# First version of a raw-Bass kernel for the whole two-layer LoRA/MoE block, on five hand-synchronised engine streams

A Trainium2 kernel in raw Bass, reviewed for correctness before it was run.

## The reference

~~~python
import numpy as np
import jax
import jax.numpy as jnp
def _softmax(x, axis=-1):
    return jax.nn.softmax(x, axis=axis)
def _gelu(x):
    return jax.nn.gelu(x, approximate=True)
def _silu(x):
    return jax.nn.silu(x)
def _sigmoid(x):
    return jax.nn.sigmoid(x)
def _layernorm(x, axis=-1, eps=1e-05):
    m = jnp.mean(x, axis=axis, keepdims=True)
    v = jnp.var(x, axis=axis, keepdims=True)
    return (x - m) / jnp.sqrt(v + eps)
def _scatter_add(tgt, idx, src, axis=0):
    return tgt.at[idx].add(src)
def _segment_sum(src, seg, n):
    return jax.ops.segment_sum(src, seg, n)
kernel_name = 'mk_adaln_ffn_d2_seqx_r8_fbfce9'
def setup_inputs(seed: int=0):
    np.random.seed(seed)
    _w = jnp.asarray
    def _rec_inputs():
        import jax
        import jax.numpy as jnp
        _rk = jax.random.key(seed)
        x = -0.000125 + 0.9999 * jax.random.normal(jax.random.fold_in(_rk, 1), (32, 32, 512), jnp.float32)
        _lenS = 32 - jax.random.randint(jax.random.fold_in(_rk, 7), (32,), 0, max(1, 32 // 4) + 1, jnp.int32)
        _lenS2 = 32 - jax.random.randint(jax.random.fold_in(_rk, 8), (32,), 0, max(1, 32 // 4) + 1, jnp.int32)
        itok_B_3_7 = jax.random.randint(jax.random.fold_in(_rk, 11), (32,), 3, 8, jnp.int32)
        itok_B_0_7 = jax.random.randint(jax.random.fold_in(_rk, 12), (32,), 0, 8, jnp.int32)
        return (x, itok_B_3_7, itok_B_0_7)
    x, itok_B_3_7, itok_B_0_7 = _rec_inputs()
    def _L0_cond_setup():
        import jax, jax.numpy as jnp
        import numpy as np
        RANK = 16
        ALPHA = 16.0
        SCALING = ALPHA / RANK
        N_ADAPTERS = 8
        IN_F = 512
        OUT_F = 512
        BATCH = 4
        SEQ = 256
        key = jax.random.key(seed)
        kx, ka, kb, ki = jax.random.split(key, 4)
        x = jax.random.normal(kx, (BATCH, SEQ, IN_F), dtype=jnp.float32)
        A = jax.random.normal(ka, (N_ADAPTERS, OUT_F, RANK), dtype=jnp.float32) * 0.02
        B = jax.random.normal(kb, (N_ADAPTERS, RANK, IN_F), dtype=jnp.float32) * 0.02
        adapter_ids = jax.random.randint(ki, (BATCH,), 0, N_ADAPTERS, dtype=jnp.int32)
        return {'x': x, 'A': A, 'B': B, 'adapter_ids': adapter_ids}
    _L0_cond_all = _L0_cond_setup()
    _L0_cond_in = {k: v for k, v in _L0_cond_all.items() if k in ('A', 'B')}
    del _L0_cond_all
    def _L0_ffn_setup():
        import jax, jax.numpy as jnp
        import numpy as np
        R = 16
        NUM_EXPERTS = 8
        TOP_K = 2
        LORA_ALPHA = 32
        SCALING = LORA_ALPHA / R
        key = jax.random.key(seed)
        ks = jax.random.split(key, 6)
        d_in, d_out = (512, 512)
        x = jax.random.normal(ks[0], (4, 256, d_in), dtype=jnp.float32)
        W_base = jax.random.normal(ks[1], (d_out, d_in), dtype=jnp.float32) * 0.02
        b_base = jax.random.normal(ks[2], (d_out,), dtype=jnp.float32) * 0.02
        W_router = jax.random.normal(ks[3], (NUM_EXPERTS, d_in), dtype=jnp.float32) * 0.01
        A = jax.random.normal(ks[4], (NUM_EXPERTS, R, d_in), dtype=jnp.float32) * 0.02
        B = jax.random.normal(ks[5], (NUM_EXPERTS, d_out, R), dtype=jnp.float32) * 0.02
        return {'x': x, 'W_base': W_base, 'b_base': b_base, 'W_router': W_router, 'A': A, 'B': B}
    _L0_ffn_all = _L0_ffn_setup()
    _L0_ffn_in = {k: v for k, v in _L0_ffn_all.items() if k in ('W_base', 'b_base', 'W_router', 'A', 'B')}
    del _L0_ffn_all
    def _L1_cond_setup():
        import jax, jax.numpy as jnp
        import numpy as np
        TOP_K = 2
        LANG_BIAS = 5.0
        SCALING = 32.0 / 16.0
        LANGUAGE_PAD_ID = -1
        key = jax.random.key(seed)
        ks = jax.random.split(key, 6)
        B, T, D, O, E, R = (4, 256, 512, 512, 8, 16)
        x = jax.random.normal(ks[0], (B, T, D), dtype=jnp.float32)
        language_ids = jax.random.randint(ks[1], (B,), 0, E).astype(jnp.int64)
        W = jax.random.normal(ks[2], (O, D), dtype=jnp.float32) * (1.0 / np.sqrt(D))
        Wr = jax.random.normal(ks[3], (E, D), dtype=jnp.float32) * (1.0 / np.sqrt(D))
        A = jax.random.normal(ks[4], (E, R, D), dtype=jnp.float32) * (1.0 / np.sqrt(D))
        Bm = jax.random.normal(ks[5], (O, R), dtype=jnp.float32) * 0.0
        Bm = jnp.broadcast_to(Bm, (E, O, R)) + jax.random.normal(ks[5], (E, O, R), dtype=jnp.float32) * 0.02
        return {'x': x, 'language_ids': language_ids, 'W': W, 'Wr': Wr, 'A': A, 'B': Bm}
    _L1_cond_all = _L1_cond_setup()
    _L1_cond_in = {k: v for k, v in _L1_cond_all.items() if k in ('W', 'Wr', 'A', 'B')}
    del _L1_cond_all
    def _L1_ffn_setup():
        import jax, jax.numpy as jnp
        import numpy as np
        LORA_R = 16
        SCALE = 16.0 / np.sqrt(16.0)
        NUM_EXPERTS = 4
        TOP_K = 2
        IN_F = 512
        OUT_F = 512
        key = jax.random.key(seed)
        k_x, k_a, k_b, k_r = jax.random.split(key, 4)
        x = jax.random.normal(k_x, (2, 256, IN_F), dtype=jnp.float32)
        A = jax.random.normal(k_a, (NUM_EXPERTS, LORA_R, IN_F), dtype=jnp.float32) * (1.0 / np.sqrt(IN_F))
        B = jax.random.normal(k_b, (NUM_EXPERTS, OUT_F, LORA_R), dtype=jnp.float32) * 0.02
        Wr = jax.random.normal(k_r, (NUM_EXPERTS, IN_F), dtype=jnp.float32) * 0.02
        return {'x': x, 'A': A, 'B': B, 'Wr': Wr}
    _L1_ffn_all = _L1_ffn_setup()
    _L1_ffn_in = {k: v for k, v in _L1_ffn_all.items() if k in ('A', 'B', 'Wr')}
    del _L1_ffn_all
    return {'x': x, 'itok_B_3_7': itok_B_3_7, 'itok_B_0_7': itok_B_0_7, 'L0_cond_A': _L0_cond_in['A'], 'L0_cond_B': _L0_cond_in['B'], 'L0_ffn_W_base': _L0_ffn_in['W_base'], 'L0_ffn_b_base': _L0_ffn_in['b_base'], 'L0_ffn_W_router': _L0_ffn_in['W_router'], 'L0_ffn_A': _L0_ffn_in['A'], 'L0_ffn_B': _L0_ffn_in['B'], 'L1_cond_W': _L1_cond_in['W'], 'L1_cond_Wr': _L1_cond_in['Wr'], 'L1_cond_A': _L1_cond_in['A'], 'L1_cond_B': _L1_cond_in['B'], 'L1_ffn_A': _L1_ffn_in['A'], 'L1_ffn_B': _L1_ffn_in['B'], 'L1_ffn_Wr': _L1_ffn_in['Wr']}
def reference(x, itok_B_3_7, itok_B_0_7, L0_cond_A, L0_cond_B, L0_ffn_W_base, L0_ffn_b_base, L0_ffn_W_router, L0_ffn_A, L0_ffn_B, L1_cond_W, L1_cond_Wr, L1_cond_A, L1_cond_B, L1_ffn_A, L1_ffn_B, L1_ffn_Wr):
    import jax
    import jax.numpy as jnp
    def _L0_cond_ref(x, A, B, adapter_ids):
        import jax, jax.numpy as jnp
        import numpy as np
        RANK = 16
        ALPHA = 16.0
        SCALING = ALPHA / RANK
        N_ADAPTERS = 8
        IN_F = 512
        OUT_F = 512
        BATCH = 4
        SEQ = 256
        B_sel = B[adapter_ids]
        A_sel = A[adapter_ids]
        Bx = jnp.einsum('bni,bri->bnr', x, B_sel)
        out = jnp.einsum('bnr,bor->bno', Bx, A_sel)
        return out * SCALING
    def _L0_ffn_ref(x, W_base, b_base, W_router, A, B):
        import jax, jax.numpy as jnp
        import numpy as np
        R = 16
        NUM_EXPERTS = 8
        TOP_K = 2
        LORA_ALPHA = 32
        SCALING = LORA_ALPHA / R
        orig_shape = x.shape
        d_in = x.shape[-1]
        x_flat = x.reshape(-1, d_in)
        logits = x_flat @ W_router.T
        probs = jax.nn.softmax(logits, axis=-1)
        topk_probs, topk_idx = jax.lax.top_k(probs, TOP_K)
        topk_probs = topk_probs / jnp.sum(topk_probs, axis=-1, keepdims=True)
        onehot = jax.nn.one_hot(topk_idx, NUM_EXPERTS, dtype=x.dtype)
        combine = jnp.einsum('nk,nke->ne', topk_probs, onehot)
        h = jnp.einsum('nd,erd->ner', x_flat, A)
        hw = h * combine[:, :, None]
        expert_out = jnp.einsum('ner,eor->no', hw, B) * SCALING
        base_out = x_flat @ W_base.T + b_base
        out = base_out + expert_out
        return out.reshape(*orig_shape[:-1], W_base.shape[0])
    def _L1_cond_ref(x, language_ids, W, Wr, A, B):
        import jax, jax.numpy as jnp
        import numpy as np
        TOP_K = 2
        LANG_BIAS = 5.0
        SCALING = 32.0 / 16.0
        LANGUAGE_PAD_ID = -1
        base = jnp.einsum('btd,od->bto', x, W)
        E = Wr.shape[0]
        logits = jnp.einsum('btd,ed->bte', x.astype(jnp.float32), Wr.astype(jnp.float32))
        expert_targets = language_ids
        valid = expert_targets >= 0
        tgt = jnp.where(valid, expert_targets, 0)
        bias = jax.nn.one_hot(tgt, E, dtype=logits.dtype) * LANG_BIAS
        bias = jnp.where(valid[:, None], bias, 0.0)
        logits = logits + bias[:, None, :]
        topw, topi = jax.lax.top_k(logits, TOP_K)
        weights = jax.nn.softmax(topw, axis=-1)
        gates = jnp.sum(jax.nn.one_hot(topi, E, dtype=weights.dtype) * weights[..., None], axis=-2)
        gates = gates.astype(x.dtype)
        h = jnp.einsum('btd,erd->bter', x, A)
        lora_out = jnp.einsum('bter,bte,eor->bto', h, gates, B)
        return base + SCALING * lora_out
    def _L1_ffn_ref(x, A, B, Wr):
        import jax, jax.numpy as jnp
        import numpy as np
        LORA_R = 16
        SCALE = 16.0 / np.sqrt(16.0)
        NUM_EXPERTS = 4
        TOP_K = 2
        IN_F = 512
        OUT_F = 512
        orig_shape = x.shape
        flat = x.reshape(-1, orig_shape[-1])
        logits = flat @ Wr.T
        topk_vals, topk_idx = jax.lax.top_k(logits, TOP_K)
        T = flat.shape[0]
        neg_inf = jnp.finfo(logits.dtype).min
        sparse = jnp.full_like(logits, neg_inf)
        rows = jnp.arange(T)[:, None]
        sparse = sparse.at[rows, topk_idx].set(topk_vals)
        gates = jax.nn.softmax(sparse, axis=-1)
        mid = jnp.einsum('tf,erf->ter', flat, A)
        all_deltas = jnp.einsum('ter,eor->teo', mid, B) * SCALE
        delta = jnp.sum(gates[:, :, None] * all_deltas, axis=1)
        return delta.reshape(*orig_shape[:-1], -1)
    x = x + _L0_ffn_ref(_L0_cond_ref(x, L0_cond_A, L0_cond_B, itok_B_3_7), L0_ffn_W_base, L0_ffn_b_base, L0_ffn_W_router, L0_ffn_A, L0_ffn_B)
    x = x + _L1_ffn_ref(_L1_cond_ref(x, itok_B_0_7, L1_cond_W, L1_cond_Wr, L1_cond_A, L1_cond_B), L1_ffn_A, L1_ffn_B, L1_ffn_Wr)
    return x
_drawn_inputs = setup_inputs
def setup_inputs(seed=0):
    import zlib
    import numpy as np
    out = dict(_drawn_inputs(seed))
    spreads = {}
    factors = {'L0_ffn_W_router': 8.0, 'L0_ffn_A': 7.113, 'L0_ffn_B': 8.0, 'L1_cond_Wr': 3.156}
    for name, (base, spread) in spreads.items():
        noise = np.random.default_rng([zlib.crc32(name.encode()), seed]).standard_normal(out[name].shape)
        drawn = base * np.exp(spread * noise) if base else spread * noise
        out[name] = jnp.asarray(drawn.astype(out[name].dtype))
    for name, factor in factors.items():
        out[name] = (out[name] * factor).astype(out[name].dtype)
    return out
~~~

## The kernel

A first version; none has passed the check yet.

The kernel computes both layers on one core by folding the linear stages together. Adapter selection becomes a 0/1 mask on H, the layer-0 FFN weights are pre-multiplied by the adapter output matrix into M1, and the layer-1 FFN input weights are pre-multiplied by the layer-1 base and LoRA weights into Q and c1BP. Top-2 routing uses a rank count that breaks ties as top_k does, followed by a masked exp and a normalisation. Two groups of 512 tokens are pipelined over eight PSUM banks, with TensorE doing transposes and matmuls, ScalarE and VectorE emptying the banks, and hand-counted semaphores ordering everything.

~~~python
from contextlib import ExitStack
import concourse.bass as bass
from concourse import mybir
P = 128
F32 = mybir.dt.float32
I32 = mybir.dt.int32
ALU = mybir.AluOpType
ACT = mybir.ActivationFunctionType
AX_X = mybir.AxisListType.X
L0_SCALE = 32.0 / 16.0
L1_SCALE = 32.0 / 16.0
FFN_SCALE = 16.0 / 16.0 ** 0.5
LANG_BIAS = 5.0
TOP_K = 2.0
def adaln_ffn_two_layers(nc, x, ids0, ids1, c0A, c0B, f0W, f0b, f0Wr, f0A, f0B, c1W, c1Wr, c1A, c1B, f1A, f1B, f1Wr, out):
    NB, S, D = x.shape
    N = NB * S
    TILES = N // P
    GROUPS = 2
    T = TILES // GROUPS
    GT = T * P
    C = D // P
    E, R = c0B.shape[0], c0B.shape[1]
    ER = E * R
    E4 = f1A.shape[0]
    ER4 = E4 * R
    NPP = ER4 + E4
    NM1 = D + ER + E
    N0 = ER + E
    NQ = ER + E + NPP
    GB = GT // S
    TPB = 2
    assert ER == P and D == 4 * P and TPB * NQ <= 512 and T == 2 * TPB
    with ExitStack() as ctx:
        def sb(name, shape, dt=F32):
            return ctx.enter_context(nc.sbuf_tensor(name, shape, dt))
        def bank(name):
            return ctx.enter_context(nc.psum_tensor(name, [P, 512], F32))
        def sem(name):
            return ctx.enter_context(nc.semaphore(name))
        x_sb = sb("x_sb", [P, TILES, D])
        c0B_sb = sb("c0B_sb", [P, D])
        c0A_sb = sb("c0A_sb", [P, E, C, R])
        f0W_sb = sb("f0W_sb", [P, C, D])
        f0A_sb = sb("f0A_sb", [P, D])
        f0Wr_sb = sb("f0Wr_sb", [E, D])
        f0b_sb = sb("f0b_sb", [C, P])
        f0B_sb = sb("f0B_sb", [P, E, C, R])
        c1W_sb = sb("c1W_sb", [P, C, D])
        c1Wr_sb = sb("c1Wr_sb", [E, D])
        c1A_sb = sb("c1A_sb", [P, D])
        c1B_sb = sb("c1B_sb", [P, E, C, R])
        pp_sb = sb("pp_sb", [NPP, D])
        f1B_sb = sb("f1B_sb", [P, E4, C, R])
        ids0_i = sb("ids0_i", [P, NB], I32)
        ids1_i = sb("ids1_i", [NB, 1], I32)
        c0A_er = sb("c0A_er", [P, C, E, R])
        f0B_er = sb("f0B_er", [P, C, E, R])
        c1B_er = sb("c1B_er", [P, C, E, R])
        f1B_er = sb("f1B_er", [P, C, E4, R])
        ident = sb("ident", [P, P])
        batch_of_token = sb("batch_of_token", [P, NB, S])
        part_i = sb("part_i", [P, 1], I32)
        part_f = sb("part_f", [P, 1])
        expert_i = sb("expert_i", [P, E], I32)
        expert_f = sb("expert_f", [P, E])
        lower8 = sb("lower8", [P, E, E])
        ids0_f = sb("ids0_f", [P, NB])
        ids1_f = sb("ids1_f", [NB, 1])
        below = sb("below", [P, NB])
        mask0 = sb("mask0", [P, NB])
        lang_bias = sb("lang_bias", [P, E])
        c0BT = sb("c0BT", [P, C, ER])
        f0T = sb("f0T", [P, C, NM1])
        M1 = sb("M1", [P, NM1])
        f0BT = sb("f0BT", [P, D])
        bcol = sb("bcol", [P, C])
        ppT = sb("ppT", [P, C, NPP])
        Q = sb("Q", [P, C, NQ])
        c1BP = sb("c1BP", [P, NPP])
        f1BT = sb("f1BT", [ER4, D])
        xT = sb("xT", [P, C, N])
        H = sb("H", [P, N])
        logits = sb("logits", [P, T, E])
        top = sb("top", [P, T])
        shifted = sb("shifted", [P, T, E])
        expd = sb("expd", [P, T, E])
        cmp = sb("cmp", [P, T, E, E])
        before = sb("before", [P, T, E, E])
        terms8 = sb("terms8", [P, T, E, E + 1])
        terms4 = sb("terms4", [P, T, E4, E4 + 1])
        rank = sb("rank", [P, T, E])
        picked = sb("picked", [P, T, E])
        total = sb("total", [P, T])
        inv = sb("inv", [P, T])
        gates = sb("gates", [P, T, E])
        gated = [sb(f"gated{g}", [P, T, ER]) for g in range(GROUPS)]
        gatedT = [sb(f"gatedT{g}", [P, GT]) for g in range(GROUPS)]
        out_sb = sb("out_sb", [P, TILES, D])
        tA, tD, w0, w1 = bank("tA"), bank("tD"), bank("w0"), bank("w1")
        cbank = [bank(f"c{i}") for i in range(2 * GROUPS)]
        wide = [w0, w1]
        ld = {k: sem("ld_" + k) for k in ("c0B", "x0", "x1", "x2", "x3", "xg1", "c0A", "f0W", "f0A", "small", "ids",
                                          "f0B", "c1W", "c1A", "c1B", "f1B", "pp")}
        consts_made = sem("consts_made")
        repacked = sem("repacked")
        pool_step = sem("pool_step")
        setup_step = sem("setup_step")
        lang_ready = sem("lang_ready")
        forA = sem("forA")
        emptiedA = sem("emptiedA")
        forD = sem("forD")
        emptiedD = sem("emptiedD")
        h0_done = sem("h0_done")
        H_ready = sem("H_ready")
        m1_done = sem("m1_done")
        M1_wide_ready = sem("M1_wide_ready")
        M1_small_ready = sem("M1_small_ready")
        log0_done = sem("log0_done")
        qp_done = sem("qp_done")
        qp_ready = sem("qp_ready")
        bp_done = sem("bp_done")
        bp_ready = sem("bp_ready")
        shifted_ready = sem("shifted_ready")
        exp_ready = sem("exp_ready")
        gated_ready = sem("gated_ready")
        gatedT_ready = sem("gatedT_ready")
        x1T_done = sem("x1T_done")
        x1T_ready = sem("x1T_ready")
        log1_done = sem("log1_done")
        mid_done = sem("mid_done")
        y_done = sem("y_done")
        y_out = sem("y_out")
        stored = sem("stored")
        dve_step = sem("dve_step")
        x_tok = x.rearrange("b s d -> (b s) d").rearrange("(i p) d -> p i d", p=P)
        out_tok = out.rearrange("b s d -> (b s) d").rearrange("(i p) d -> p i d", p=P)
        def er_rows(w):
            return w.rearrange("e r d -> (e r) d")
        def four_rows(w):
            return w.rearrange("e (p j) r -> p e (j r)", j=C)
        def o4(ap):
            return ap.rearrange("q (p j) -> q j p", j=C)
        ident_v = ident[:, :]
        block = ctx.enter_context(nc.Block())
        @block.sync
        def _(sp):
            sp.dma_start(c0B_sb[:, :], er_rows(c0B)).then_inc(ld["c0B"], 16)
            for i in range(T):
                sp.dma_start(x_sb[:, i, :], x_tok[:, i, :]).then_inc(ld[f"x{i}"], 16)
            sp.dma_start(c0A_sb[:, :, :, :].rearrange("p e j r -> p e (j r)"), four_rows(c0A)).then_inc(ld["c0A"], 16)
            sp.dma_start(x_sb[:, T:TILES, :], x_tok[:, T:TILES, :]).then_inc(ld["xg1"], 16)
            sp.dma_start(f0B_sb[:, :, :, :].rearrange("p e j r -> p e (j r)"), four_rows(f0B)).then_inc(ld["f0B"], 16)
            sp.dma_start(c1W_sb[:, :, :], c1W.rearrange("(p j) d -> p j d", j=C)).then_inc(ld["c1W"], 16)
            sp.dma_start(c1B_sb[:, :, :, :].rearrange("p e j r -> p e (j r)"), four_rows(c1B)).then_inc(ld["c1B"], 16)
            sp.dma_start(f1B_sb[:, :, :, :].rearrange("p e j r -> p e (j r)"), four_rows(f1B)).then_inc(ld["f1B"], 16)
            for i in range(TILES):
                sp.wait_ge(y_out, i + 1)
                sp.dma_start(out_tok[:, i, :], out_sb[:, i, :]).then_inc(stored, 16)
            sp.wait_ge(stored, 16 * TILES)
        @block.gpsimd
        def _(pool):
            nc.gpsimd.memset(ident[:, :], 0.0).then_inc(pool_step, 1)
            pool.wait_ge(pool_step, 1)
            nc.gpsimd.affine_select(out=ident[:, :], in_=ident[:, :], compare_op=ALU.not_equal, fill=1.0, base=0,
                                    pattern=[[-1, P]], channel_multiplier=1).then_inc(consts_made, 1)
            nc.gpsimd.iota(part_i[:, :], pattern=[[0, 1]], base=0, channel_multiplier=1).then_inc(consts_made, 1)
            nc.gpsimd.iota(expert_i[:, :], pattern=[[1, E]], base=0, channel_multiplier=0).then_inc(consts_made, 1)
            nc.gpsimd.memset(lower8[:, :, :], 1.0).then_inc(pool_step, 1)
            pool.wait_ge(pool_step, 2)
            nc.gpsimd.affine_select(out=lower8[:, :, :], in_=lower8[:, :, :], compare_op=ALU.is_gt, fill=0.0, base=0,
                                    pattern=[[1, E], [-1, E]], channel_multiplier=0).then_inc(consts_made, 1)
            for e in range(E):
                nc.gpsimd.memset(terms8[:, :, e, E:E + 1], float(E - 1 - e))
            for e in range(E4):
                last = nc.gpsimd.memset(terms4[:, :, e, E4:E4 + 1], float(E4 - 1 - e))
            last.then_inc(consts_made, 1)
            nc.gpsimd.memset(batch_of_token[:, :, :], 0.0).then_inc(pool_step, 1)
            pool.wait_ge(pool_step, 3)
            nc.gpsimd.affine_select(out=batch_of_token[:, :, :], in_=batch_of_token[:, :, :], compare_op=ALU.not_equal,
                                    fill=1.0, base=0, pattern=[[-1, NB], [0, S]],
                                    channel_multiplier=1).then_inc(consts_made, 1)
            for k, src, dst in (("c0A", c0A_sb, c0A_er), ("f0B", f0B_sb, f0B_er), ("c1B", c1B_sb, c1B_er),
                                ("f1B", f1B_sb, f1B_er)):
                pool.wait_ge(ld[k], 16)
                nc.gpsimd.tensor_copy(dst[:, :, :, :], src[:, :, :, :].rearrange("p e j r -> p j e r")).then_inc(repacked, 1)
        @block.scalar
        def _(act):
            act.dma_start(ids0_i[:, :], ids0.rearrange("(a b) -> a b", a=1).to_broadcast([P, NB])).then_inc(ld["ids"], 16)
            act.dma_start(ids1_i[:, :], ids1.rearrange("(b a) -> b a", a=1)).then_inc(ld["ids"], 16)
            act.dma_start(f0W_sb[:, :, :], f0W.rearrange("(k p) d -> p k d", p=P)).then_inc(ld["f0W"], 16)
            act.dma_start(f0A_sb[:, :], er_rows(f0A)).then_inc(ld["f0A"], 16)
            act.dma_start(f0Wr_sb[:, :], f0Wr).then_inc(ld["small"], 16)
            act.dma_start(c1Wr_sb[:, :], c1Wr).then_inc(ld["small"], 16)
            act.dma_start(f0b_sb[:, :], f0b.rearrange("(c p) -> c p", p=P)).then_inc(ld["small"], 16)
            act.dma_start(pp_sb[0:ER4, :], er_rows(f1A)).then_inc(ld["pp"], 16)
            act.dma_start(pp_sb[ER4:NPP, :], f1Wr).then_inc(ld["pp"], 16)
            act.dma_start(c1A_sb[:, :], er_rows(c1A)).then_inc(ld["c1A"], 16)
            seen = [0]
            def filled():
                seen[0] += 1
                act.wait_ge(forA, seen[0])
            def exps(n, e):
                act.wait_ge(shifted_ready, n)
                nc.scalar.activation(expd[:, :, 0:e], shifted[:, :, 0:e], ACT.Exp).then_inc(exp_ready, 1)
            def tview(cols, n):
                return tA[:, 0:cols * n].rearrange("p (c n) -> p c n", n=n)
            def x_tile(i):
                filled()
                nc.scalar.copy(xT[:, :, i * P:(i + 1) * P], tview(C, P)).then_inc(emptiedA, 1)
            def gated_T(g, rows):
                filled()
                nc.scalar.copy(gatedT[g][0:rows, :], tA[0:rows, :]).then_inc(emptiedA, 1)
            filled()
            nc.scalar.copy(c0BT[:, :, :], tview(C, ER)).then_inc(emptiedA, 1)
            x_tile(1)
            x_tile(3)
            for j in (1, 3):
                filled()
                nc.scalar.copy(f0T[:, j, 0:D], tA[:, :]).then_inc(emptiedA, 1)
            filled()
            nc.scalar.copy(f0T[:, :, D + ER:NM1], tview(C, E))
            nc.scalar.copy(Q[:, :, ER:ER + E], tA[:, C * E:2 * C * E].rearrange("p (c n) -> p c n", n=E))
            nc.scalar.copy(bcol[:, :], tA[:, 2 * C * E:2 * C * E + C])
            at = 2 * C * E + C
            nc.scalar.copy(ppT[:, :, :], tA[:, at:at + C * NPP].rearrange("p (c n) -> p c n", n=NPP)).then_inc(emptiedA, 1)
            act.wait_ge(m1_done, 1)
            nc.scalar.copy(M1[:, D:NM1], cbank[3][:, 0:N0]).then_inc(M1_small_ready, 1)
            x_tile(5)
            x_tile(7)
            filled()
            nc.scalar.copy(Q[:, :, 0:ER], tview(C, ER)).then_inc(emptiedA, 1)
            exps(1, E)
            filled()
            nc.scalar.activation(o4(f0BT[:, :]), tview(C, P), ACT.Copy, scale=L0_SCALE).then_inc(emptiedA, 1)
            filled()
            nc.scalar.activation(o4(f1BT[:, :]), tA[0:ER4, :].rearrange("p (c n) -> p c n", n=P), ACT.Copy,
                                 scale=FFN_SCALE).then_inc(emptiedA, 1)
            gated_T(0, ER)
            act.wait_ge(qp_done, 1)
            nc.scalar.copy(Q[:, :, ER + E:NQ], w1[:, 0:C * NPP].rearrange("p (c n) -> p c n", n=NPP)).then_inc(qp_ready, 1)
            act.wait_ge(bp_done, 1)
            nc.scalar.activation(c1BP[:, :], w0[:, 0:NPP], ACT.Copy, scale=L1_SCALE).then_inc(bp_ready, 1)
            exps(2, E)
            gated_T(1, ER)
            exps(3, E)
            gated_T(0, ER)
            exps(4, E4)
            gated_T(0, ER4)
            exps(5, E)
            def emit(i):
                act.wait_ge(y_done, i + 1)
                nc.scalar.copy(out_sb[:, i, :], wide[i % 2][:, :]).then_inc(y_out, 1)
            for i in range(T):
                emit(i)
            gated_T(1, ER)
            exps(6, E4)
            gated_T(1, ER4)
            for i in range(T, TILES):
                emit(i)
        @block.vector
        def _(dve):
            steps = [0]
            def step(ins):
                steps[0] += 1
                ins.then_inc(dve_step, 1)
                dve.wait_ge(dve_step, steps[0])
            seen = [0]
            def filled():
                seen[0] += 1
                dve.wait_ge(forD, seen[0])
            def x_tile(i):
                filled()
                nc.vector.tensor_copy(xT[:, :, i * P:(i + 1) * P],
                                      tD[:, :].rearrange("p (c n) -> p c n", n=P)).then_inc(emptiedD, 1)
            nc.vector.memset(lang_bias[:, :], 0.0).then_inc(setup_step, 1)
            dve.wait_ge(consts_made, 3)
            dve.wait_ge(ld["ids"], 32)
            nc.vector.tensor_copy(part_f[:, :], part_i[:, :]).then_inc(setup_step, 1)
            nc.vector.tensor_copy(expert_f[:, :], expert_i[:, :]).then_inc(setup_step, 1)
            nc.vector.tensor_copy(ids0_f[:, :], ids0_i[:, :]).then_inc(setup_step, 1)
            nc.vector.tensor_copy(ids1_f[:, :], ids1_i[:, :]).then_inc(setup_step, 1)
            dve.wait_ge(setup_step, 5)
            nc.vector.tensor_scalar(mask0[:, :], ids0_f[:, :], -float(R), part_f[:, 0:1], ALU.mult,
                                    ALU.add).then_inc(setup_step, 1)
            nc.vector.tensor_scalar(lang_bias[0:NB, :], expert_f[0:NB, :], ids1_f[:, 0:1], LANG_BIAS, ALU.is_equal,
                                    ALU.mult).then_inc(lang_ready, 1)
            dve.wait_ge(setup_step, 6)
            nc.vector.tensor_single_scalar(below[:, :], mask0[:, :], float(R) - 0.5, op=ALU.is_lt).then_inc(setup_step, 1)
            dve.wait_ge(setup_step, 7)
            nc.vector.scalar_tensor_tensor(out=mask0[:, :], in0=mask0[:, :], scalar=-0.5, in1=below[:, :], op0=ALU.is_gt,
                                           op1=ALU.mult).then_inc(setup_step, 1)
            def H_group(g):
                if g == 0:
                    dve.wait_ge(setup_step, 8)
                dve.wait_ge(h0_done, g + 1)
                m = mask0[:, g * GB:(g + 1) * GB].unsqueeze(2).to_broadcast([P, GB, S])
                nc.vector.tensor_tensor(H[:, g * GT:(g + 1) * GT].rearrange("p (b s) -> p b s", s=S),
                                        w0[:, :].rearrange("p (b s) -> p b s", s=S), m, ALU.mult).then_inc(H_ready, 1)
            def gate(g, e_count, log_at, h_at, terms):
                e = e_count
                n = T * e
                lg = logits[:, :, 0:e]
                for k in range(T // TPB):
                    b = cbank[2 * g + k]
                    w = h_at[1]
                    last = nc.vector.tensor_copy(logits[:, k * TPB:(k + 1) * TPB, 0:e],
                                                 b[:, 0:TPB * w].rearrange("p (t n) -> p t n", n=w)[:, :, log_at:log_at + e])
                step(last)
                nc.vector.tensor_reduce(top[:, :], lg, axis=AX_X, op=ALU.max).then_inc(dve_step, 1)
                steps[0] += 1
                cm = cmp[:, :, 0:e, 0:e]
                bf = before[:, :, 0:e, 0:e]
                nc.vector.tensor_tensor(cm, lg.unsqueeze(2).to_broadcast([P, T, e, e]),
                                        lg.unsqueeze(3).to_broadcast([P, T, e, e]), ALU.is_ge).then_inc(dve_step, 1)
                steps[0] += 1
                dve.wait_ge(dve_step, steps[0] - 1)
                nc.vector.tensor_tensor(shifted[:, :, 0:e], lg, top[:, :].unsqueeze(2).to_broadcast([P, T, e]),
                                        ALU.subtract).then_inc(shifted_ready, 1)
                dve.wait_ge(dve_step, steps[0])
                step(nc.vector.tensor_tensor(bf, cm, lower8[:, 0:e, 0:e].unsqueeze(1).to_broadcast([P, T, e, e]), ALU.mult))
                step(nc.vector.tensor_tensor(terms[:, :, :, 0:e], bf, bf.rearrange("p t a b -> p t b a"), ALU.subtract))
                step(nc.vector.tensor_reduce(rank[:, :, 0:e], terms[:, :, :, :], axis=AX_X, op=ALU.add))
                gates_done[0] += 1
                dve.wait_ge(exp_ready, gates_done[0])
                step(nc.vector.scalar_tensor_tensor(out=picked[:, :, 0:e], in0=rank[:, :, 0:e], scalar=TOP_K,
                                                    in1=expd[:, :, 0:e], op0=ALU.is_lt, op1=ALU.mult))
                step(nc.vector.reduce_sum(total[:, :], picked[:, :, 0:e], axis=AX_X))
                step(nc.vector.reciprocal(inv[:, :], total[:, :]))
                step(nc.vector.tensor_tensor(gates[:, :, 0:e], picked[:, :, 0:e],
                                             inv[:, :].unsqueeze(2).to_broadcast([P, T, e]), ALU.mult))
                for k in range(T // TPB):
                    b = cbank[2 * g + k]
                    o, w = h_at
                    h = b[:, 0:TPB * w].rearrange("p (t n) -> p t n", n=w)[:, :, o:o + e * R]
                    last = nc.vector.tensor_tensor(
                        gated[g][:, k * TPB:(k + 1) * TPB, 0:e * R].rearrange("p t (e r) -> p t e r", r=R),
                        h.rearrange("p t (e r) -> p t e r", r=R),
                        gates[:, k * TPB:(k + 1) * TPB, 0:e].unsqueeze(3).to_broadcast([P, TPB, e, R]), ALU.mult)
                last.then_inc(gated_ready, 1)
            gates_done = [0]
            def x1T_group(g):
                for j in range(C):
                    n = g * C + j
                    dve.wait_ge(x1T_done, n + 1)
                    t = xT[:, j, g * GT:(g + 1) * GT]
                    nc.vector.scalar_tensor_tensor(out=t, in0=wide[j % 2][:, :], scalar=bcol[:, j:j + 1], in1=t,
                                                   op0=ALU.add, op1=ALU.add).then_inc(x1T_ready, 1)
            x_tile(0)
            x_tile(2)
            H_group(0)
            for j in (0, 2):
                filled()
                nc.vector.tensor_copy(f0T[:, j, 0:D], tD[:, :]).then_inc(emptiedD, 1)
            filled()
            nc.vector.tensor_copy(f0T[:, :, D:D + ER], tD[:, :].rearrange("p (c n) -> p c n", n=ER)).then_inc(emptiedD, 1)
            dve.wait_ge(m1_done, 1)
            nc.vector.tensor_copy(M1[:, 0:D], w1[:, :]).then_inc(M1_wide_ready, 1)
            x_tile(4)
            x_tile(6)
            dve.wait_ge(consts_made, 5)
            dve.wait_ge(log0_done, 1)
            gate(0, E, ER, (0, N0), terms8)
            H_group(1)
            dve.wait_ge(log0_done, 2)
            gate(1, E, ER, (0, N0), terms8)
            dve.wait_ge(emptiedA, 6)
            x1T_group(0)
            dve.wait_ge(log1_done, 1)
            gate(0, E, ER, (0, NQ), terms8)
            x1T_group(1)
            dve.wait_ge(mid_done, 1)
            gate(0, E4, ER + E + ER4, (ER + E, NQ), terms4)
            dve.wait_ge(log1_done, 2)
            gate(1, E, ER, (0, NQ), terms8)
            dve.wait_ge(mid_done, 2)
            gate(1, E4, ER + E + ER4, (ER + E, NQ), terms4)
        @block.tensor
        def _(pe):
            usedA = [0]
            usedD = [0]
            def bankA():
                if usedA[0]:
                    pe.wait_ge(emptiedA, usedA[0])
                usedA[0] += 1
                return tA
            def bankD():
                if usedD[0]:
                    pe.wait_ge(emptiedD, usedD[0])
                usedD[0] += 1
                return tD
            def four(dst, src):
                for c in range(C):
                    s = src(c)
                    k = s.shape[0]
                    m = s.shape[1]
                    last = nc.tensor.transpose(dst[0:m, c * k:(c + 1) * k], s, ident[0:k, 0:k])
                return last
            def x_tile(i):
                b, s = (bankA(), forA) if i % 2 else (bankD(), forD)
                four(b, lambda c: x_sb[:, i, c * P:(c + 1) * P]).then_inc(s, 1)
            def h0(g):
                for c in range(C):
                    last = nc.tensor.matmul(w0[:, :], c0BT[:, c, :], xT[:, c, g * GT:(g + 1) * GT], start=(c == 0),
                                            stop=(c == C - 1))
                last.then_inc(h0_done, 1)
            def log0(g):
                for t in range(T):
                    b = cbank[2 * g + t // TPB]
                    o = (t % TPB) * N0
                    i = g * T + t
                    last = nc.tensor.matmul(b[:, o:o + N0], H[:, i * P:(i + 1) * P], M1[:, D:NM1], start=True, stop=True,
                                            skip_group_check=True)
                last.then_inc(log0_done, 1)
            def gated_T(g, rows, n):
                pe.wait_ge(gated_ready, n)
                four(bankA(), lambda t: gated[g][:, t, 0:rows]).then_inc(forA, 1)
            def x1T(g):
                for j in range(C):
                    n = g * C + j
                    if n >= 2:
                        pe.wait_ge(x1T_ready, n - 1)
                    b = wide[j % 2]
                    nc.tensor.matmul(b[:, :], M1[:, j * P:(j + 1) * P], H[:, g * GT:(g + 1) * GT], start=True, stop=False)
                    nc.tensor.matmul(b[:, :], f0BT[:, j * P:(j + 1) * P], gatedT[g][:, :], start=False,
                                     stop=True).then_inc(x1T_done, 1)
            def log1(g):
                pe.wait_ge(x1T_ready, (g + 1) * C)
                for t in range(T):
                    b = cbank[2 * g + t // TPB]
                    o = (t % TPB) * NQ
                    i = g * T + t
                    for c in range(C):
                        nc.tensor.matmul(b[:, o:o + NQ], xT[:, c, i * P:(i + 1) * P], Q[:, c, :],
                                         start=(c == 0 and t % TPB == 0), stop=False, skip_group_check=True)
                    last = nc.tensor.matmul(b[:, o + ER:o + ER + E],
                                            batch_of_token[:, i * (P // S):(i + 1) * (P // S), :].rearrange("p b s -> p (b s)"),
                                            lang_bias[:, :], start=False, stop=True, skip_group_check=True)
                last.then_inc(log1_done, 1)
            def mid(g):
                for t in range(T):
                    b = cbank[2 * g + t // TPB]
                    o = (t % TPB) * NQ + ER + E
                    last = nc.tensor.matmul(b[:, o:o + NPP], gatedT[g][:, t * P:(t + 1) * P], c1BP[:, :], start=False,
                                            stop=True, skip_group_check=True)
                last.then_inc(mid_done, 1)
            def y(g):
                for t in range(T):
                    i = g * T + t
                    b = wide[i % 2]
                    if i >= 2:
                        pe.wait_ge(y_out, i - 1)
                    for c in range(C):
                        nc.tensor.matmul(b[:, c * P:(c + 1) * P], xT[:, c, i * P:(i + 1) * P], ident[:, :], is_transpose=True,
                                         start=(c == 0), stop=False, skip_group_check=True)
                    nc.tensor.matmul(b[:, :], gatedT[g][0:ER4, t * P:(t + 1) * P], f1BT[:, :], start=False, stop=True,
                                     skip_group_check=True).then_inc(y_done, 1)
            pe.wait_ge(consts_made, 1)
            pe.wait_ge(ld["c0B"], 16)
            four(bankA(), lambda c: c0B_sb[:, c * P:(c + 1) * P]).then_inc(forA, 1)
            for i in range(T):
                pe.wait_ge(ld[f"x{i}"], 16)
                x_tile(i)
            pe.wait_ge(emptiedA, 3)
            pe.wait_ge(emptiedD, 2)
            h0(0)
            pe.wait_ge(ld["f0W"], 16)
            for j in range(C):
                b, s = (bankA(), forA) if j % 2 else (bankD(), forD)
                four(b, lambda k: o4(f0W_sb[:, k, :])[:, j, :]).then_inc(s, 1)
            pe.wait_ge(ld["f0A"], 16)
            four(bankD(), lambda j: o4(f0A_sb[:, :])[:, j, :]).then_inc(forD, 1)
            pe.wait_ge(ld["small"], 48)
            pe.wait_ge(ld["pp"], 32)
            b = bankA()
            four(b[:, 0:C * E], lambda j: o4(f0Wr_sb[:, :])[:, j, :])
            four(b[:, C * E:2 * C * E], lambda c: c1Wr_sb[:, c * P:(c + 1) * P])
            at = 2 * C * E
            nc.tensor.transpose(b[:, at:at + C], f0b_sb[:, :], ident[0:C, 0:C])
            at += C
            four(b[:, at:at + C * NPP], lambda j: o4(pp_sb[:, :])[:, j, :]).then_inc(forA, 1)
            pe.wait_ge(repacked, 1)
            pe.wait_ge(emptiedA, 6)
            pe.wait_ge(emptiedD, 5)
            for j in range(C):
                a = c0A_er[:, j, :, :].rearrange("p e r -> p (e r)")
                nc.tensor.matmul(cbank[3][:, 0:N0], a, f0T[:, j, D:NM1], start=(j == 0), stop=(j == C - 1))
                last = nc.tensor.matmul(w1[:, :], a, f0T[:, j, 0:D], start=(j == 0), stop=(j == C - 1))
            last.then_inc(m1_done, 1)
            pe.wait_ge(ld["xg1"], 16)
            for i in range(T, TILES):
                x_tile(i)
            pe.wait_ge(H_ready, 1)
            pe.wait_ge(M1_small_ready, 1)
            log0(0)
            pe.wait_ge(emptiedA, 8)
            pe.wait_ge(emptiedD, 7)
            h0(1)
            pe.wait_ge(ld["c1A"], 16)
            four(bankA(), lambda c: c1A_sb[:, c * P:(c + 1) * P]).then_inc(forA, 1)
            pe.wait_ge(ld["c1W"], 16)
            pe.wait_ge(M1_wide_ready, 1)
            for c in range(C):
                for j in range(C):
                    last = nc.tensor.matmul(w1[:, c * NPP:(c + 1) * NPP], c1W_sb[:, j, c * P:(c + 1) * P], ppT[:, j, :],
                                            start=(j == 0), stop=(j == C - 1), skip_group_check=True)
            last.then_inc(qp_done, 1)
            pe.wait_ge(H_ready, 2)
            log0(1)
            pe.wait_ge(repacked, 3)
            for j in range(C):
                last = nc.tensor.matmul(w0[:, 0:NPP], c1B_er[:, j, :, :].rearrange("p e r -> p (e r)"), ppT[:, j, :], start=(j == 0), stop=(j == C - 1))
            last.then_inc(bp_done, 1)
            pe.wait_ge(repacked, 2)
            four(bankA(), lambda j: f0B_er[:, j, :, :].rearrange("p e r -> p (e r)")).then_inc(forA, 1)
            pe.wait_ge(repacked, 4)
            pe.wait_ge(consts_made, 6)
            four(bankA(), lambda j: f1B_er[:, j, :, :].rearrange("p e r -> p (e r)")).then_inc(forA, 1)
            gated_T(0, ER, 1)
            pe.wait_ge(qp_ready, 1)
            pe.wait_ge(bp_ready, 1)
            pe.wait_ge(emptiedA, 12)
            x1T(0)
            log1(0)
            gated_T(1, ER, 2)
            pe.wait_ge(emptiedA, 13)
            x1T(1)
            gated_T(0, ER, 3)
            pe.wait_ge(emptiedA, 14)
            mid(0)
            log1(1)
            gated_T(0, ER4, 4)
            pe.wait_ge(emptiedA, 15)
            y(0)
            gated_T(1, ER, 5)
            pe.wait_ge(emptiedA, 16)
            mid(1)
            gated_T(1, ER4, 6)
            pe.wait_ge(emptiedA, 17)
            y(1)
_INS = ['x', 'itok_B_3_7', 'itok_B_0_7', 'L0_cond_A', 'L0_cond_B', 'L0_ffn_W_base', 'L0_ffn_b_base', 'L0_ffn_W_router',
        'L0_ffn_A', 'L0_ffn_B', 'L1_cond_W', 'L1_cond_Wr', 'L1_cond_A', 'L1_cond_B', 'L1_ffn_A', 'L1_ffn_B', 'L1_ffn_Wr']
_OUTS = [((32, 32, 512), 'float32')]
def kernel(**inputs):
    import numpy as _np
    import concourse.bacc as _bacc
    from concourse import mybir as _mybir
    from concourse.bass_utils import run_bass_kernel_spmd as _run
    nc = _bacc.Bacc("TRN2", target_bir_lowering=False, num_devices=1)
    arrays, args = {}, []
    for name in _INS:
        a = _np.ascontiguousarray(inputs[name])
        arrays[f"in_{name}_dram"] = a
        args.append(nc.dram_tensor(f"in_{name}_dram", a.shape, _mybir.dt.from_np(a.dtype), kind="ExternalInput").ap())
    for i, (shape, dtype) in enumerate(_OUTS):
        dt = _mybir.dt.from_np(_np.dtype(dtype))
        args.append(nc.dram_tensor(f"out_{i}_dram", shape, dt, kind="ExternalOutput").ap())
    adaln_ffn_two_layers(nc, *args)
    r = _run(nc, [arrays], core_ids=[0])
    got = tuple(r.results[0][f"out_{i}_dram"] for i in range(len(_OUTS)))
    return got[0]
~~~

## The check

The check is the build for the chip, then a run in the instruction-level simulator with its race detector on. The run must end, and the outputs must be finite and agree with the reference within bounds. The ways it can end:

A. it passes
B. a data race: two accesses to the same memory (SBUF, PSUM or DRAM) that nothing orders, a PSUM bank conflict among them
C. a semaphore race: a wait that different increments can meet, or an increment or clear that is not ordered with a wait and can change what the wait sees
D. deadlock or hang: instructions wait on each other for ever, whether the build finds the cycle, the simulator stops, or the run times out
E. NaN or inf turns up in an output or on the way
F. wrong values: finite, but they differ from the reference by more than the check allows
G. a read of memory that was never written or still holds another tile's data, or an access out of bounds
H. the build refuses the kernel: no space, an operand or instruction that the hardware rules do not allow, or a check of the builder such as low-precision accumulation
I. the chip stops the program with an error

## The review, before the run

Sizes: ER=128, NPP=68, N0=136, NQ=204, T=4, GT=512. Two tiles of NQ use 408 of a bank's 512 columns. The eight `bank()` calls fill PSUM exactly. SBUF comes to roughly 135 KB per partition, and there are 48 semaphores.

**tA and tD.** PE fills tA 17 times: c0B, x1, x3, f0W j=1 and j=3, the small pack, x5, x7, c1A, f0B, f1B, then six gated transposes. ScalarE calls `filled()` 17 times in the same order. tD has seven fills: x0, x2, two f0W, f0A, x4, x6. VectorE matches them. `bankA()` and `bankD()` wait for the previous emptying before reuse. The literal waits (`emptiedA` 3, 6, 8, 12 to 17 and `emptiedD` 2, 5, 7) name the right copies.

**w0 and w1.**
- h0(1) overwrites w0 after `H_ready` 1, and bp does so after `H_ready` 2.
- qp overwrites w1 after `M1_wide_ready`.
- x1T(0) follows `qp_ready` and `bp_ready`. Inside x1T, `n - 1` is the read of the same bank two steps earlier.
- y(0) follows log1(1), which waits for `x1T_ready` 8. Later y tiles wait for `y_out` i-1, which is the emit of tile i-2.

**cbank.** cbank[3] first holds the narrow part of M1 and is released by `M1_small_ready`. log1(g) and mid(g) follow the `gated_ready` wait that ends VectorE's reads of those banks. The six gates and PE's waits 1 to 6 are in the same order.

**Written bits.** log1 starts only at `c == 0 and t % TPB == 0`. The second tile's columns are therefore clear and get overwritten, then accumulated. The language-bias and mid matmuls add to set columns.

**Cycles.** The tightest chain is PE `H_ready` 2, VectorE gate(0), `exp_ready` 1, ScalarE after fill 9. PE issues c1A before that wait, so it resolves. ScalarE emits tiles 0 to 3 after exps(5), which needs only log1(1), already issued before y(0). No cycle was found.

**Same-engine hazards.** Each gate step waits on `dve_step`. `shifted` and `expd` are closed by the `shifted_ready`/`exp_ready` pair. `gates` is rewritten only after a wait on a later VectorE instruction. GpSimd memset-then-select pairs wait on `pool_step`.

**`lang_ready` is never waited on.** PE reads `lang_bias` after `x1T_ready` 4, whose increments sit on later VectorE instructions. With in-order completion, on which every `last.then_inc` here also relies, the read is ordered. `x1T_group(1)` waits only for `emptiedA` 6 itself, but `x1T_done` carries PE's waits for 8 and 13.

**DMA.** Semaphores shared by several DMAs (`small` 48, `pp` 32, `ids` 32, `stored` 128) are awaited only at their totals.

**Layouts.** c0A, f0W, f0A, f0Wr, c1W, pp and the B matrices agree on d=4p+j where they contract. x, c0B, c1A, c1Wr and bcol agree on d=c*128+p. `o4(f0BT)` and `o4(f1BT)` restore natural column order.

**Uninitialised reads.** All slices of f0T, M1 and Q are written. The bias rows above 31 are zeroed. The last column of each `terms` buffer is preset.

**Numerics.** rank counts earlier entries that are ≥ plus later entries that are >, which is top_k's tie rule. The scales 2, 2 and 4 are each applied once. Everything is fp32; reassociation could flip only a near-tied route.

**Least trust.** In y(), four `is_transpose=True` matmuls share one bank with a start only at c=0. A plain matmul with `start=False` then adds onto them. This needs fp32 transposes to set their bits and not clear their neighbours'. The Trainium skill's PSUM page says a 1- or 2-byte transpose clears the bank's bits whatever its flag, but that an fp32 transpose did set the bit on its outputs. If the simulator cleared per transpose, columns 0 to 383 would lose x1. If the builder objected to a transpose inside a group, it would refuse the kernel. The fp32 statement favours the code.

Chances: A 0.67, B 0.08, C 0.02, D 0.03, E 0.01, F 0.10, G 0.02, H 0.06, I 0.01

Forecast: A

## The result

The version passed the check.

## Why

One run is shown and it passed, so the slips named below are reasoned from the code and are not run.

**Output banks in `y()`.** Four fp32 transposes fill a bank with `start=(c == 0), stop=False`, then a matmul with `start=False, stop=True` adds to all 512 columns. The first start clears the bank's bits and the others overwrite clear columns. The pass fits transposes that set their own columns' bits and leave their neighbours' alone. With `start=True` on every transpose, each would clear its predecessors' bits, and the matmul would overwrite x1 in columns 0 to 383.

**Two tiles per bank in `log1`.** `start=(c == 0 and t % TPB == 0)` gives one clear for 408 columns. The second tile's first matmul finds clear bits and overwrites. With `start=(c == 0)`, the second tile's start would clear the first tile's bits, and `mid` would overwrite the first tile's 68 pre-projected columns instead of adding to them.

**tA and tD.** One bank carries 17 fills and the other seven. `bankA()` waits for `usedA[0]` emptyings before it counts a new one. The literal waits follow the same numbering: fill 6 is the small pack, 8 is x7, and 12 to 17 are the gated transposes. The wait `pe.wait_ge(emptiedA, 12)` before `x1T(0)` covers `gatedT[0]`, and also `f0BT` from fill 10. With 11 there, the read of `gatedT[0]` would rest on `qp_ready` and `bp_ready`, which ScalarE raises on instructions after fill 12's copy. A wait for 12 before `x1T(1)` would leave its first read of `gatedT[1]` unordered.

**`gated` and `gatedT` reuse.** The second `gate(0, ...)` waits for `log1_done` 1, and PE issues that work after it has transposed the first `gated[0]`. The next one waits for `mid_done` 1, issued after the second transpose. ScalarE rewrites `gatedT[0]` only on fills 14 and 15. PE issues them after `x1T(0)` and `mid(0)` respectively, which read the earlier contents. Group 1 has the same shape.

**`xT` in place.** VectorE overwrites `xT` after `x1T_done`, which PE raises after both `h0` passes. Odd tiles come from ScalarE. For group 1 their order reaches VectorE through PE, which waited for `emptiedA` 8 before `h0(1)`.

**w0 and w1.** In `x1T`, `pe.wait_ge(x1T_ready, n - 1)` is the read of the same bank two steps back. In `y`, `pe.wait_ge(y_out, i - 1)` is the emit of tile i-2. One less in either wait would let PE write a bank still being read.

**`lang_bias`.** `lang_ready` is raised and never awaited. PE reaches `lang_bias` through `pe.wait_ge(x1T_ready, (g + 1) * C)`, whose increments sit on later VectorE instructions.

**Routing.** `rank` counts earlier experts that are greater or equal and later ones that are strictly greater, which is the reference's tie rule.

The evidence does not settle how the race detector models in-order completion on one engine. It also gives neither the size of the numerical error nor how near any token came to a routing tie.

## On a chip

The Trainium skill's PSUM page reports that an fp32 transpose set its bits on trn2, which favours `y()`, but this transpose-then-add sequence was not run on a chip. Nothing shown tests whether the chip's fp32 matmul rounding, or the `Exp` rounding that reaches layer 1's logits through the layer-0 gates, would choose the same two experts for a nearly tied token. The code leaves `lang_bias` ordered only by later VectorE completions, with no wait of its own.

## The review in hindsight

The forecast was right. The deciding step was to number the 17 fills of tA against ScalarE's 17 `filled()` calls and then check each literal `emptiedA` wait against that list. The place it trusted least, `y()`, was settled on the right distinction: fp32 transposes set their bits, while 1- or 2-byte ones clear the bank.

It also saw that `lang_ready` is never awaited, and it looked for another path instead of calling a race. That path rests on in-order completion, which it stated as a condition.

There is a real gap. For `gated` and `gatedT` it checked the read-after-write side: the six gates and PE's waits come in the same order, and the `emptiedA` waits 12 to 17 name the right copies. It did not close the write-after-read side: what keeps VectorE from rewriting `gated[0]` while PE still transposes it, and ScalarE from rewriting `gatedT[0]` while `x1T(0)` still reads it. The lines `dve.wait_ge(log1_done, 1)` and `dve.wait_ge(mid_done, 1)` close the first, and ScalarE's `filled()` waits on `forA` close the second, each with PE's program order.

## What to carry to other kernels

When one PSUM bank serves many fills, number the fills on the writer and the emptyings on the reader, and check every literal wait against that list. Where several results share a bank and something adds to them later, allow one start for each such use of the bank, on its first matmul, and check that each later write falls on clear bits or is meant to add. A semaphore that nobody awaits is not yet a fault: look for an increment on a later compute instruction of the same engine that the reader does wait for, and state that the order rests on in-order completion. A later DMA's increment need not serve: the Trainium skill's DMA page says that completion is not FIFO per issuing engine. For buffers used again, check the write-after-read side as well as the read-after-write.
